# A change to a kernel

A Trainium2 kernel in Tile. Each change is traced through the code before it is run; then its result is given, and at the end why.

## The inputs

From the reference program:

~~~python
kernel_name = 'mk_sandwich_d4_jaxref_r8_61e971'
~~~

The reference program's inputs, by name, type and shape:

~~~text
L0_attn_x: float32 [8, 512, 128]
L0_attn_Wq: float32 [128, 128]
L0_attn_Wk: float32 [128, 128]
L0_attn_Wv: float32 [128, 128]
L0_ffn_W_r: float32 [128, 128]
L0_ffn_W_k: float32 [128, 128]
L0_ffn_W_v: float32 [128, 128]
L0_ffn_mu_r: float32 [128]
L0_ffn_mu_k: float32 [128]
L1_attn_t_k: float32 [128, 128]
L1_attn_t_v: float32 [128, 128]
L1_attn_t_q: float32 [128, 128]
L1_attn_W1: float32 [32, 128]
L1_attn_b1: float32 [32]
L1_attn_W2: float32 [128, 32]
L1_attn_b2: float32 [128]
L1_ffn_w_switch: float32 [128, 8]
L1_ffn_b_switch: float32 [8]
L1_ffn_w1: float32 [8, 128, 512]
L1_ffn_b1: float32 [8, 512]
L1_ffn_w2: float32 [8, 512, 128]
L1_ffn_b2: float32 [8, 128]
L2_attn_W_qkv: float32 [384, 128]
L2_ffn_gate_w: float32 [8, 128]
L2_ffn_ln_w: float32 [128]
L2_ffn_ln_b: float32 [128]
L2_ffn_fc1s: float32 [8, 512, 128]
L2_ffn_b1s: float32 [8, 512]
L2_ffn_fc2s: float32 [8, 128, 512]
L2_ffn_b2s: float32 [8, 128]
L3_attn_Wqkv: float32 [384, 128]
L3_attn_bqkv: float32 [384]
L3_attn_Wout: float32 [128, 128]
L3_attn_bout: float32 [128]
L3_ffn_W1: float32 [4, 128, 512]
L3_ffn_b1: float32 [4, 512]
L3_ffn_W2: float32 [4, 512, 128]
L3_ffn_b2: float32 [4, 128]
L3_ffn_Wu: float32 [128, 1]
L3_ffn_bu: float32 [1]
~~~

## The kernel

This version passes the check below. Parts that the changes do not touch are left out, as marked.

~~~python
from contextlib import ExitStack, contextmanager
import concourse.bass as bass
import concourse.tile as tile
from concourse import mybir
from concourse._compat import with_exitstack
F32 = mybir.dt.float32
I32 = mybir.dt.int32
AF = mybir.ActivationFunctionType
ALU = mybir.AluOpType
AX = mybir.AxisListType
PSUM = bass.MemoryType.PSUM
DRAM = bass.MemoryType.DRAM
P = 128
B = 8
S = 512
D = 128
NJ = S // P
NT = B * NJ
T = B * S
NE = 8
# ... lines 21 to 49 left out
class Ctx:
    def __init__(self, es: ExitStack, tc: tile.TileContext, consts: bass.AP):
# ... lines 52 to 56 left out
        self.dram = pool("dram", 1, space=DRAM)
        self.c = self.keep.tile([P, C_ALL], F32, name="consts_sb", tag="consts_sb")
        nc.sync.dma_start(self.c, consts)
        self.ident = self.c[:, C_ID : C_ID + P]
        self.triu = self.c[:, C_TRIU : C_TRIU + P]
        self.ones = self.keep.tile([P, P], F32, name="ones", tag="ones")
        nc.vector.memset(self.ones, 1.0)
        self.mhalf = self.keep.tile([P, 8], F32, name="mhalf", tag="mhalf")
        nc.vector.memset(self.mhalf, -0.5)
        self.x = [self.keep.tile([P, NJ, D], F32, name=f"x{b}", tag=f"x{b}") for b in range(B)]
# ... lines 67 to 74 stand in the diff
    def layer(self, name, ring=0):
        self.side = bass.opposite_side(self.side)
        self.ring = ring
        self.turn = 0
        with ExitStack() as es:
            self.w = es.enter_context(self.tc.tile_pool(name=name, bufs=2, side=self.side))
            self.ps = es.enter_context(self.tc.tile_pool(name=name + "_ps", bufs=2, space=PSUM))
            if ring:
                es.enter_context(self.tc.manual_schedule())
            yield
    def bank(self, name):
        self.turn += 1
        return self.ps.tile([P, 512], F32, name=name, tag=f"bank{self.turn % self.ring}", bufs=1)
    def tr(self, name):
        return self.bank(name) if self.ring else self.ps.tile([P, 512], F32, name=name, tag="tr")
    def big(self, name):
        return self.ps.tile([P, 2, 512], F32, name=name, tag="s")
    def acc(self, name):
        return self.bank(name) if self.ring else self.ps.tile([P, 512], F32, name=name, tag="o")
    def work(self, shape, name, bufs=2, dtype=F32):
        return self.w.tile(shape, dtype, name=name, tag=name, bufs=bufs)
    def common(self, shape, name, bufs=2, dtype=F32):
        return self.shared.tile(shape, dtype, name=name, tag=name, bufs=bufs)
    def const(self, shape, name, dtype=F32):
        return self.home.tile(shape, dtype, name=name, tag=name)
    def transposed(self, w, name, out=None):
        nc = self.nc
# ... lines 102 to 108 stand in the diff
        for at in range(0, k, 4):
            m = min(4, k - at)
            t = self.tr("wtr")
            for i in range(m):
                nc.tensor.transpose(t[:cols, i * n : (i + 1) * n], raw[:, at + i, :], self.ident[:n, :n])
            nc.vector.tensor_copy(out[:, at * n : (at + m) * n], t[:cols, : m * n])
        return out
    def row(self, v, name):
        t = self.const([P, v.shape[0]], name)
        self.nc.sync.dma_start(t, v.partition_broadcast(P))
        return t
# ... lines 120 to 126 stand in the diff
        for i in range(f // P):
            nc.tensor.transpose(t[:, i * n : (i + 1) * n], raw[:, i * P : (i + 1) * P], self.ident[:n, :n])
        nc.vector.tensor_copy(out.rearrange("p f e -> p (f e)"), t[:, : f // P * n])
        return out
    def stats(self, src):
        nc = self.nc
        st = self.common([P, NJ, 6], "ln_st", bufs=6)
        mv = self.common([P, NJ, 2], "ln_mv", bufs=6)
# ... lines 135 to 140 left out
        rs = self.common([P, NJ], "ln_rs", bufs=6)
        nc.gpsimd.tensor_tensor(rs, ve, self.mhalf[:, :NJ], ALU.pow)
        return mv, rs
    def norm(self, dst, src):
        mv, rs = self.stats(src)
        for j in range(NJ):
            self.nc.vector.tensor_scalar(
# ... lines 148 to 167 stand in the diff
        t = self.tr("flip")
        for j in range(NJ):
            self.nc.tensor.transpose(t[:, j * P : (j + 1) * P], src[:, j, :], self.ident)
# ... lines 171 to 181 stand in the diff
        self.bulk = []
    def add(self, gen):
        self.first.append(gen)
    def add_bulk(self, gen):
        self.bulk.append(gen)
    def step(self, queue, gen):
        try:
            self.credit -= next(gen) or 0.0
        except StopIteration:
            queue.remove(gen)
# ... lines 192 to 197 stand in the diff
    def shorten(self, n):
        while len(self.bulk) > n:
            self.step(self.bulk, self.bulk[0])
    def drain(self, gen=None):
        if gen is not None:
            while gen in self.first:
                self.step(self.first, gen)
# ... lines 205 to 207 left out
class Attention:
    NPAD = 5
    LEAD = 6
    def __init__(self, cx: Ctx):
        self.cx = cx
        self.pads = []
        for i in range(self.NPAD):
            ts = [cx.const([P, NJ, 4, 32], f"pad_{w}{i}") for w in "qkv"]
            for w, t in zip("qkv", ts):
                cx.nc.gpsimd.memset(t, 0.0)
                if w != "q":
                    cx.nc.gpsimd.memset(t[:, :, :, 8:9], 1.0)
            self.pads.append(ts)
    def flipped(self, pad, name):
        cx, nc = self.cx, self.cx.nc
# ... lines 223 to 229 stand in the diff
        nc = self.cx.nc
        qp, kp, vp = self.pads[n % self.NPAD]
        nc.gpsimd.memset(qp[:, :, :, 8:9], 0.0)
        nc.gpsimd.tensor_copy(qp[:, :, :, 0:8], q)
        nc.gpsimd.tensor_copy(kp[:, :, :, 0:8], k)
        nc.gpsimd.tensor_copy(vp[:, :, :, 0:8], v)
    def run(self, n_calls, load, dst, done, scale, bg):
        cx, nc = self.cx, self.cx.nc
        total = NJ * n_calls
        qt, kt, qm, es, os, ots = {}, {}, {}, {}, {}, {}
        def score(g, h):
            n, c = divmod(g, NJ)
            qp = self.pads[n % self.NPAD][0]
            r = slice(32 * h, 32 * h + 32)
            s = cx.bank("at_s")
            nc.tensor.matmul(s, qt[n][r, c * P : (c + 1) * P], kt[n][r, :], start=True, stop=True)
            nc.vector.tensor_reduce(qp[:, c, h, 8:9], s, AX.X, ALU.max, negate=True)
        def weigh(g, h):
            n, c = divmod(g, NJ)
            r = slice(32 * h, 32 * h + 32)
# ... lines 250 to 256 stand in the diff
            if c == 0:
                os[n] = cx.ps.tile([P, S], F32, name="at_o", tag="o", bufs=1)
            vp = self.pads[n % self.NPAD][2]
            e = es.pop(g)
# ... lines 261 to 281 left out
        for g in range(-self.LEAD - 8, total + 2):
# ... lines 283 to 310 left out
            n, c = divmod(g - 1, NJ)
            if c == NJ - 1 and 0 <= n < n_calls:
                finish(n)
# ... lines 314 to 333 stand in the diff
            sb = cx.work([P, 3, D], "l0_qkv")
            nc.scalar.copy(sb.rearrange("p i d -> p (i d)"), ps[:, : 3 * D])
# ... lines 336 to 346 stand in the diff
        qkv = cx.work([P, 3, 4, 32], "l0_in", bufs=3)
        src = scratch[b, j].rearrange("i (h t) (u f) -> i (t u) h f", h=4, u=4)
        for i in range(3):
            nc.sync.dma_start(qkv[:, i], src[i])
        return [qkv[:, i].rearrange("p h (c d) -> p c h d", c=NJ) for i in range(3)]
    def dst(n):
        outs[n] = cx.work([P, 4, NJ, 8], "l0_out", bufs=3)
        return outs[n].rearrange("p h c d -> p c h d")
    def done(n):
        b, j = divmod(n, NJ)
        if j == 0:
            ys[b] = cx.work([P, NJ, D], "l0_y")
        dr = cx.dram.tile([P, D], F32, name=f"l0_o_{b}_{j}", tag=f"l0_o_{b}_{j}")
        nc.sync.dma_start(
            dr.rearrange("(h t) (u f) -> (t u) h f", h=4, u=4), outs.pop(n).rearrange("p h c d -> p h (c d)")
# ... lines 362 to 591 stand in the diff
    top = cx.work([P, n, 1], name + "_top")
    nc.vector.tensor_reduce(top, logits, AX.X, ALU.max)
    ex = cx.work([P, n, NE], name + "_ex")
    nc.vector.tensor_sub(ex, logits, top.to_broadcast([P, n, NE]))
    nc.scalar.activation(ex, ex, AF.Exp)
# ... lines 597 to 600 left out
def listed(cx: Ctx, name, sel, cap):
# ... lines 602 to 606 left out
    for half in range(2):
        ps = cx.acc(name + "_pre_ps")
# ... lines 609 to 619 left out
        first = cx.work([P, 1], name + "_first")
        nc.vector.tensor_copy(first, xs[:, 0:1])
        last = cx.work([P, 1], name + "_last")
# ... lines 623 to 629 left out
        for q in range(4):
            e = 4 * half + q
            r = slice(32 * q, 32 * q + 32)
            for s in range(ns):
                gs = cx.acc(name + "_row_ps")
# ... lines 635 to 648 left out
def gather(nc, dst, table, idx):
    nc.gpsimd.indirect_dma_start(
        out=dst,
        out_offset=None,
# ... lines 653 to 687 stand in the diff
    nc.vector.tensor_mul(scale, scale, pmax)
    eq = cx.work([P, NT, NE], "l1f_eq")
    e8 = cx.c[:, C_E8 : C_E8 + NE].unsqueeze(1).to_broadcast([P, NT, NE])
    nc.vector.tensor_tensor(eq, logits, top.to_broadcast([P, NT, NE]), ALU.is_equal)
    nc.vector.tensor_mul(eq, eq, e8)
    best = cx.work([P, NT, 1], "l1f_best")
# ... lines 694 to 700 left out
    for e in range(NE):
# ... lines 702 to 710 left out
        xt = cx.work([D, cap], "l1f_xT")
        nc.vector.tensor_copy(xt, t[:, :cap])
        ht = cx.work([P, NF, cap], "l1f_hT")
# ... lines 714 to 741 left out
def l2_attn(cx: Ctx, W_qkv):
    nc = cx.nc
    H = 16
    A = D + H
# ... lines 746 to 750 left out
    for b in range(B):
        _, xt = cx.normed_flipped(b)
# ... lines 753 to 760 left out
        sq = cx.work([P, NJ, 2 * D], "l2a_sq")
# ... lines 762 to 771 left out
    for b in range(B):
        sp, vo = qks[b], vos[b]
        nc.scalar.activation(sp, sp, AF.Ln, bias=1.0)
        kv = cx.acc("l2a_kv_ps")
# ... lines 776 to 780 left out
        qt = cx.work([P, S], "l2a_qT")
# ... lines 782 to 799 left out
def l2_ffn(cx: Ctx, gate_w, ln_w, ln_b, fc1s, b1s, fc2s, b2s):
    nc = cx.nc
    F = 512
    NF = F // P
    cap = T // NE
    ns = cap // P
    R = D + NE
# ... lines 807 to 810 left out
    b2b = cx.row(b2s.rearrange("e d -> (e d)"), "w2f_b2")
    table = cx.dram.tile([T, R], F32, name="l2f_x", tag="l2f_x")
    summed = cx.dram.tile([T, D], F32, name="l2f_out", tag="l2f_out")
    by_tile = lambda t, b: t[b * S : (b + 1) * S, :].rearrange("(j p) d -> p j d", p=P)
    score = cx.work([P, NE, NT], "l2f_score", bufs=1)
    for b in range(B):
        xn, xt = cx.normed_flipped(b)
        nc.sync.dma_start(by_tile(summed, b), xn)
        ps = cx.acc("l2f_log_ps")
# ... lines 820 to 823 left out
        logits = cx.work([P, NJ, NE], "l2f_logits")
        nc.vector.tensor_copy(logits, ps[:, : NJ * NE].rearrange("p (j e) -> p j e", j=NJ))
        _, ex, inv = softmax_parts(cx, "l2f", logits)
# ... lines 827 to 840 left out
        ps = cx.acc("l2f_count_ps")
# ... lines 842 to 868 left out
    step = 1
# ... lines 870 to 884 left out
    for e in range(NE):
# ... lines 886 to 900 left out
        xt = cx.work([D, cap], "l2f_xT")
        nc.vector.tensor_copy(xt, t)
        ht = cx.work([P, NF, cap], "l2f_hT")
# ... lines 904 to 929 left out
def l3(cx: Ctx, at: Attention, ffn, Wqkv, bqkv, Wout, bout):
    nc = cx.nc
    H = 16
    G = H // 4
    w = cx.transposed(Wqkv, "w3a")
    wo = cx.transposed(Wout, "w3a_o")
    bb = cx.row(bqkv, "w3a_b")
    bo = cx.row(bout, "w3a_bo")
    rope = cx.c[:, C_ROPE : C_ROPE + NJ * 16].rearrange("p (j c d) -> p j c d", j=NJ, c=2)
# ... lines 939 to 947 stand in the diff
        v = vs[b] = cx.work([P, NJ, D], "l3_v")
# ... lines 949 to 955 stand in the diff
            cos = rope[:, j, 0, :].unsqueeze(1).to_broadcast([P, 2 * H, 8])
            lo = rope[:, j, 1, 0:4].unsqueeze(1).to_broadcast([P, 2 * H, 4])
            hi = rope[:, j, 1, 4:8].unsqueeze(1).to_broadcast([P, 2 * H, 4])
            nc.gpsimd.tensor_mul(qk[:, j], r, cos)
            u = cx.work([P, 2 * H, 8], "l3_u")
# ... lines 961 to 967 stand in the diff
            bg.drain(projects[b])
            if b + 1 < B:
                projects[b + 1] = project(b + 1)
                bg.add(projects[b + 1])
        v4 = vs[b].rearrange("p j (h d) -> p j h d", d=8)
        h = slice(4 * g, 4 * g + 4)
        k = slice(H + 4 * g, H + 4 * g + 4)
        return qks[b][:, :, h, :], qks[b][:, :, k, :], v4[:, :, h, :]
    def dst(n):
# ... lines 977 to 984 left out
    def residual(b):
        yield
        ot = cx.work([P, S], "l3_oT", bufs=1)
        cx.flip(ot, os.pop(b))
        yield 0.5
        ps = cx.acc("l3_out_ps")
# ... lines 991 to 1002 stand in the diff
    projects[0] = project(0)
    bg.add(projects[0])
    ffn.load()
    at.run(B * G, load, dst, done, 8.0**-0.5, bg)
class L3Ffn:
    E, F = 4, 512
    NF = F // P
    def __init__(self, cx: Ctx, W1, b1, W2, b2, Wu, bu, out):
        self.cx = cx
        self.args = W1, b1, W2, b2, Wu, bu
        self.out = out
    def load(self):
        cx, nc = self.cx, self.cx.nc
        E, F, NF = self.E, self.F, self.NF
        W1, b1, W2, b2, Wu, bu = self.args
        self.wu = cx.const([D, 1], "w3f_u")
        nc.sync.dma_start(self.wu, Wu)
        self.nbu = cx.row(bu, "w3f_bu")
        self.b2 = cx.const([E, D], "w3f_b2")
        nc.sync.dma_start(self.b2, b2)
        self.raw_b1 = cx.const([E, F], "w3f_b1raw")
        nc.sync.dma_start(self.raw_b1, b1)
        self.b1c = None
        self.w1 = cx.const([D, E, F], "w3f_1")
        nc.sync.dma_start(self.w1, W1.rearrange("e d f -> d e f"))
        self.w2 = cx.const([P, E, NF, D], "w3f_2")
        for e in range(E):
            nc.sync.dma_start(self.w2[:, e], W2[e].rearrange("(f p) d -> p f d", p=P))
    def head(self, b, bg):
        cx, nc = self.cx, self.cx.nc
        E, F, NF = self.E, self.F, self.NF
# ... lines 1034 to 1046 left out
        xn = cx.work([P, NJ, D], "l3f_xn", bufs=1)
        yield from cx.norm_pieces(xn, cx.x[b])
        xt = cx.work([P, S], "l3f_xT")
        cx.flip(xt, xn)
        yield 0.5
        ps = cx.bank("l3f_u_ps")
# ... lines 1053 to 1072 left out
        ps = cx.bank("l3f_b2_ps")
        for j in range(NJ):
            js = slice(j * P, (j + 1) * P)
# ... lines 1076 to 1080 left out
    def body(self, b, bg, xt, wt, o):
        cx, nc = self.cx, self.cx.nc
        E, NF = self.E, self.NF
        hts = {}
        def hidden(e, f):
            if f == 0:
                hts[e] = cx.work([P, NF, S], "l3f_hT")
            hp = cx.bank("l3f_h_ps")
            nc.tensor.matmul(hp, self.w1[:, e, f * P : (f + 1) * P], xt, start=True, stop=True)
            nc.scalar.activation(hts[e][:, f], hp, AF.Relu, bias=self.b1c[:, f, e : e + 1])
        def result(e, j):
            js = slice(j * P, (j + 1) * P)
# ... lines 1093 to 1112 left out
        cx, nc = self.cx, self.cx.nc
# ... lines 1114 to 1118 left out
def kernel_body(ctx: ExitStack, tc: tile.TileContext, a: dict, out: bass.AP):
    cx = Ctx(ctx, tc, a["consts"])
    nc = tc.nc
    for b in range(B):
# ... lines 1123 to 1146 stand in the diff
    p = np.arange(P)
    c[:, C_ID : C_ID + P] = np.eye(P)
    c[:, C_TRIU : C_TRIU + P] = p[:, None] <= p[None, :]
    same = (p[:, None] // 8) == (p[None, :] // 8)
# ... lines 1151 to 1176 left out
def kernel(**inputs):
# ... lines 1178 to 1183 left out
    args = {
# ... lines 1185 to 1192 left out
~~~

## The check

Each version is built for the chip and then run in the instruction-level simulator with its race detector on. The run must end, and the outputs must be finite and agree with the reference within bounds. A version can fail by a data race, a semaphore race, a deadlock, NaN or inf, wrong values, a read of memory that it has not written, or a refusal by the build. The simulator fills memory that was never written with NaN and refuses most reads of bytes that still belong to an earlier tile. Tile gives a tile its slot at its first write; tiles of one tag take their slots in the order in which the code first writes them, while other ready work may be reordered; a deadlock over slots is found when the kernel is built.

## Change 1, to the kernel above

~~~diff
--- before.py
+++ after.py
@@ -67,8 +67,8 @@
         self.side = "left"
         self.home = self.keep
     @contextmanager
-    def between(self):
-        with self.tc.tile_pool(name="between", bufs=1) as self.home:
+    def phase(self, name):
+        with self.tc.tile_pool(name=name, bufs=1) as self.home:
             yield
         self.home = self.keep
     @contextmanager
@@ -102,7 +102,7 @@
         rows, cols = w.shape
         n = min(rows, P)
         k = rows // n
-        raw = self.common([P, 3 * P], "raw", bufs=3)[:n, : k * cols].rearrange("p (k c) -> p k c", k=k)
+        raw = self.work([P, 3 * P], "raw", bufs=3)[:n, : k * cols].rearrange("p (k c) -> p k c", k=k)
         nc.sync.dma_start(raw, w.rearrange("(k p) c -> p k c", p=n))
         if out is None:
             out = self.const([cols, rows], name)
@@ -120,7 +120,7 @@
     def columns(self, v, name):
         nc = self.nc
         n, f = v.shape
-        raw = self.common([NE, f], "raw_b")[:n]
+        raw = self.work([NE, f], "raw_b")[:n]
         nc.sync.dma_start(raw, v)
         out = self.const([P, f // P, n], name)
         t = self.tr("col")
@@ -148,20 +148,23 @@
                 dst[:, j, :], src[:, j, :], mv[:, j, 0:1], rs[:, j : j + 1], ALU.subtract, ALU.mult
             )
     def norm_pieces(self, dst, src):
+        nc = self.nc
         mv, rs = self.stats(src)
+        yield 1.6
         yield
-        yield
-        for j in range(NJ):
-            self.nc.vector.tensor_scalar(
-                dst[:, j, :], src[:, j, :], mv[:, j, 0:1], rs[:, j : j + 1], ALU.subtract, ALU.mult
+        off = self.common([P, NJ], "ln_off", bufs=6)
+        nc.vector.scalar_tensor_tensor(off, mv[:, :, 0], -1.0, rs, ALU.mult, ALU.mult)
+        for j in range(NJ):
+            nc.scalar.activation(
+                dst[:, j, :], src[:, j, :], AF.Identity, bias=off[:, j : j + 1], scale=rs[:, j : j + 1]
             )
-        yield
+        yield 0.5
     def add_norm(self, b, src):
-        t = self.common([P, NJ, D], "ln_out")
+        t = self.work([P, NJ, D], "ln_out")
         self.norm(t, src)
         self.nc.gpsimd.tensor_add(self.x[b], self.x[b], t)
     def normed(self, b, bufs=2):
-        xn = self.common([P, NJ, D], "xn", bufs=bufs)
+        xn = self.work([P, NJ, D], "xn", bufs=bufs)
         self.norm(xn, self.x[b])
         return xn
     def flip(self, dst, src):
@@ -171,11 +174,11 @@
         self.nc.scalar.copy(dst, t)
     def normed_flipped(self, b):
         xn = self.normed(b)
-        xt = self.common([P, S], "xnT")
+        xt = self.work([P, S], "xnT")
         self.flip(xt, xn)
         return xn, xt
 class Background:
-    def __init__(self, share=0.0):
+    def __init__(self, share):
         self.share = share
         self.credit = 0.0
         self.first = []
@@ -192,6 +195,10 @@
     def pull(self):
         self.credit = min(self.credit + self.share, 2 * self.share)
         for gen in list(self.first):
+            if self.credit <= 0.0:
+                break
+            self.first.remove(gen)
+            self.first.append(gen)
             self.step(self.first, gen)
         while self.bulk and self.credit > 0.0:
             self.step(self.bulk, self.bulk[0])
@@ -223,7 +230,7 @@
         t = cx.bank(name + "_ps")
         for c in range(NJ):
             nc.tensor.transpose(t[:, c * P : (c + 1) * P], pad[:, c].rearrange("p h d -> p (h d)"), cx.ident)
-        out = cx.work([P, S], name, bufs=4)
+        out = cx.work([P, S], name, bufs=4 if name == "at_k" else 2)
         nc.scalar.copy(out, t)
         return out
     def fill(self, n, q, k, v):
@@ -250,7 +257,7 @@
             s = cx.bank("at_st")
             nc.tensor.matmul(s, kt[n][r, c * P : (c + 1) * P], qm[n][r, :], start=True, stop=True)
             if g not in es:
-                es[g] = cx.work([P, 4, S], "at_e", bufs=3)
+                es[g] = cx.work([P, 4, S], "at_e", bufs=2)
             nc.scalar.activation(es[g][:, h, :], s, AF.Exp, scale=scale)
         def total_up(g):
             n, c = divmod(g, NJ)
@@ -314,20 +321,20 @@
             if is_s or is_t:
                 bg.pull()
         bg.drain()
-def l0_attn(cx: Ctx, at: Attention, Wq, Wk, Wv):
+def l0(cx: Ctx, at: Attention, Wq, Wk, Wv, mix, learn):
     nc = cx.nc
     wt = cx.const([D, 3, D], "w0")
     for i, w in enumerate((Wq, Wk, Wv)):
         cx.transposed(w, f"w0_{i}", wt[:, i, :])
     wt = wt.rearrange("p i d -> p (i d)")
-    xns, scratch, ys, outs, projects = {}, {}, {}, {}, {}
-    bg = Background()
+    xns, scratch, ys, outs, projects, finished = {}, {}, {}, {}, {}, []
+    bg = Background(1.6)
     def project(b):
         xn = xns[b] = cx.work([P, NJ, D], "l0_xn", bufs=4)
         yield from cx.norm_pieces(xn, cx.x[b])
-        xt = cx.common([P, S], "xnT")
+        xt = cx.work([P, S], "l0_xnT", bufs=1)
         cx.flip(xt, xn)
-        yield
+        yield 0.5
         for j in range(NJ):
             ps = cx.acc("l0_qkv_ps")
             nc.tensor.matmul(ps[:, : 3 * D], xt[:, j * P : (j + 1) * P], wt, start=True, stop=True)
@@ -336,11 +343,14 @@
             dr = cx.dram.tile([3, P, D], F32, name=f"l0_qkv_{b}_{j}", tag=f"l0_qkv_{b}_{j}")
             nc.sync.dma_start(dr.rearrange("i p d -> p i d"), sb)
             scratch[b, j] = dr
-            yield
+            yield 0.9
     def load(n):
         b, j = divmod(n, NJ)
         if j == 0:
             bg.drain(projects[b])
+            if b == 0:
+                bg.add(mix.load())
+                bg.add(learn.load())
             if b + 1 < B:
                 projects[b + 1] = project(b + 1)
                 bg.add(projects[b + 1])
@@ -362,230 +372,360 @@
         )
         nc.sync.dma_start(ys[b][:, j, :], dr)
         if j == NJ - 1:
-            bg.add(residual(b))
+            finished.append(b)
+    def residuals():
+        for b in range(B):
+            while b not in finished:
+                yield
+            for _ in range(6):
+                yield
+            yield from residual(b)
+            mix.ready.append(b)
     def residual(b):
         y, xn = ys.pop(b), xns.pop(b)
-        for _ in range(6):
-            yield
         nc.gpsimd.tensor_add(y, y, xn)
         yield
         st = cx.work([P, 6], "l0_st")
         nc.vector.bn_stats(st, y.rearrange("p j d -> p (j d)"))
         mv = cx.work([P, 2], "l0_mv")
         nc.vector.bn_aggr(mv, st)
-        yield
+        yield 0.8
         ps = cx.acc("l0_mean_ps")
         nc.tensor.matmul(ps[:, 0:1], cx.ones, mv[:, 0:1], start=True, stop=True)
-        yield
         mean = cx.work([P, 1], "l0_mean")
         nc.vector.tensor_scalar_mul(mean, ps[:, 0:1], 1.0 / P)
         dev = cx.work([P, 1], "l0_dev")
         nc.vector.tensor_sub(dev, mv[:, 0:1], mean)
         var = cx.work([P, 1], "l0_var")
         nc.vector.scalar_tensor_tensor(var, dev, dev, mv[:, 1:2], ALU.mult, ALU.add)
-        yield
+        yield 0.4
         ps = cx.acc("l0_var_ps")
         nc.tensor.matmul(ps[:, 0:1], cx.ones, var, start=True, stop=True)
-        yield
         ve = cx.work([P, 1], "l0_ve")
         nc.vector.tensor_scalar(ve, ps[:, 0:1], 1.0 / P, EPS, ALU.mult, ALU.add)
         rs = cx.work([P, 1], "l0_rs")
         nc.gpsimd.tensor_tensor(rs, ve, cx.mhalf[:, 0:1], ALU.pow)
-        yield
+        yield 0.2
         nc.vector.tensor_scalar(y, y, mean, rs, ALU.subtract, ALU.mult)
-        yield
-        t = cx.common([P, NJ, D], "ln_out")
+        yield 0.7
+        t = cx.work([P, NJ, D], "l0_ln", bufs=1)
         yield from cx.norm_pieces(t, y)
         nc.gpsimd.tensor_add(cx.x[b], cx.x[b], t)
+        yield
     projects[0] = project(0)
     bg.add(projects[0])
+    for chain in (residuals(), mix.chain(learn), learn.chain(), learn.serve_chain()):
+        bg.add(chain)
     at.run(B * NJ, load, dst, done, 1.0, bg)
-def l0_ffn(cx: Ctx, W_r, W_k, W_v, mu_r, mu_k):
-    nc = cx.nc
-    wr, wk, wv = (cx.transposed(w, f"w0f_{i}") for i, w in enumerate((W_r, W_k, W_v)))
-    mu = cx.const([D, 2], "mu")
-    nc.sync.dma_start(mu[:, 0:1], mu_r.rearrange("(d o) -> d o", o=1))
-    nc.sync.dma_start(mu[:, 1:2], mu_k.rearrange("(d o) -> d o", o=1))
-    nu = cx.const([D, 2], "nu")
-    nc.vector.tensor_scalar(nu, mu, -1.0, 1.0, ALU.mult, ALU.add)
-    for b in range(B):
-        xn = cx.normed(b)
-        xt = cx.work([P, S + 1], "l0f_xT")
-        nc.vector.memset(xt[:, 0:1], 0.0)
+class Mix:
+    def __init__(self, cx: Ctx, W_r, W_k, W_v, mu_r, mu_k):
+        self.cx = cx
+        self.args = W_r, W_k, W_v, mu_r, mu_k
+        self.ready = []
+    def chain(self, learn):
+        for b in range(B):
+            while b not in self.ready:
+                yield
+            yield from self.batch(b)
+            learn.ready.append(b)
+    def load(self):
+        cx, nc = self.cx, self.cx.nc
+        W_r, W_k, W_v, mu_r, mu_k = self.args
+        self.mu = cx.const([D, 2], "mu")
+        nc.sync.dma_start(self.mu[:, 0:1], mu_r.rearrange("(d o) -> d o", o=1))
+        nc.sync.dma_start(self.mu[:, 1:2], mu_k.rearrange("(d o) -> d o", o=1))
+        raws = []
+        for i, w in enumerate((W_r, W_k, W_v)):
+            raws.append(cx.work([P, D], f"l0f_raw{i}", bufs=1))
+            nc.sync.dma_start(raws[-1], w)
+        self.nu = cx.const([D, 2], "nu")
+        yield
+        yield
+        yield
+        nc.vector.tensor_scalar(self.nu, self.mu, -1.0, 1.0, ALU.mult, ALU.add)
+        t = cx.bank("l0f_w_ps")
+        for i in range(3):
+            nc.tensor.transpose(t[:, i * P : (i + 1) * P], raws[i], cx.ident)
+        w = cx.const([P, 3, P], "w0f")
+        nc.scalar.copy(w[:, 0:2, :].rearrange("p i d -> p (i d)"), t[:, : 2 * P])
+        nc.scalar.mul(w[:, 2, :], t[:, 2 * P : 3 * P], 0.5)
+        self.wr, self.wk, self.wv = (w[:, i, :] for i in range(3))
+        yield 0.4
+    def batch(self, b):
+        cx, nc = self.cx, self.cx.nc
+        mu, nu = self.mu, self.nu
+        xn = cx.work([P, NJ, D], "l0f_t")
+        yield from cx.norm_pieces(xn, cx.x[b])
+        xt = cx.work([P, S + 1], "l0f_xT", bufs=1)
+        nc.gpsimd.memset(xt[:, 0:1], 0.0)
         cx.flip(xt[:, 1:], xn)
+        yield 0.5
         mixed = []
         for i in range(2):
-            t = cx.work([P, S], f"l0f_prev{i}")
-            nc.vector.tensor_scalar_mul(t, xt[:, 0:S], nu[:, i : i + 1])
-            m = cx.work([P, S], f"l0f_mix{i}")
-            nc.vector.scalar_tensor_tensor(m, xt[:, 1:], mu[:, i : i + 1], t, ALU.mult, ALU.add)
+            m = cx.work([P, S], f"l0f_mix{i}", bufs=1)
+            nc.vector.tensor_scalar_mul(m, xt[:, 0:S], nu[:, i : i + 1])
+            nc.vector.scalar_tensor_tensor(m, xt[:, 1:], mu[:, i : i + 1], m, ALU.mult, ALU.add)
             mixed.append(m)
+            yield 1.0
         xr, xk = mixed
-        rp = cx.acc("l0f_r_ps")
+        kp = cx.bank("l0f_k_ps")
+        nc.tensor.matmul(kp, self.wk, xk, start=True, stop=True)
+        k = cx.work([P, S], "l0f_k", bufs=1)
+        nc.scalar.activation(k, kp, AF.Relu)
+        yield 0.9
+        nc.scalar.activation(k, k, AF.Square)
+        rp = cx.bank("l0f_r_ps")
         for j in range(NJ):
             js = slice(j * P, (j + 1) * P)
-            nc.tensor.matmul(rp[:, js], xr[:, js], wr, start=True, stop=True)
-        r = cx.work([P, S], "l0f_r")
-        nc.scalar.activation(r, rp, AF.Sigmoid)
-        kp = cx.acc("l0f_k_ps")
-        nc.tensor.matmul(kp, wk, xk, start=True, stop=True)
-        k = cx.work([P, S], "l0f_k")
-        nc.scalar.activation(k, kp, AF.Relu)
-        k2 = cx.work([P, S], "l0f_k2")
-        nc.vector.tensor_mul(k2, k, k)
-        vp = cx.acc("l0f_v_ps")
+            nc.tensor.matmul(rp[:, js], xr[:, js], self.wr, start=True, stop=True)
+        r = cx.work([P, S], "l0f_r", bufs=1)
+        nc.scalar.activation(r, rp, AF.Tanh, scale=0.5)
+        yield 0.9
+        vp = cx.bank("l0f_v_ps")
         for j in range(NJ):
             js = slice(j * P, (j + 1) * P)
-            nc.tensor.matmul(vp[:, js], k2[:, js], wv, start=True, stop=True)
-        o = cx.work([P, NJ, D], "l0f_o")
-        nc.vector.tensor_mul(o.rearrange("p j d -> p (j d)"), r, vp)
-        cx.add_norm(b, o)
-def l1_attn(cx: Ctx, t_k, t_v, t_q, W1, b1, W2, b2):
-    nc = cx.nc
+            nc.tensor.matmul(vp[:, js], k[:, js], self.wv, start=True, stop=True)
+        o = cx.work([P, NJ, D], "l0f_t")
+        nc.vector.scalar_tensor_tensor(o.rearrange("p j d -> p (j d)"), r, 1.0, vp, ALU.add, ALU.mult)
+        yield 0.9
+        t = cx.work([P, NJ, D], "l0f_t")
+        yield from cx.norm_pieces(t, o)
+        nc.gpsimd.tensor_add(cx.x[b], cx.x[b], t)
+        yield
+class Learn:
     H = 32
-    LR = 0.001
-    step = -LR * 2.0 / (S * D)
-    tk, tv, tq = (cx.transposed(w, f"w1a_{i}") for i, w in enumerate((t_k, t_v, t_q)))
-    ntv = cx.const([D, D], "w1a_ntv")
-    nc.vector.tensor_scalar_mul(ntv, tv, -1.0)
-    w1t = cx.transposed(W1, "w1a_w1t")
-    w2t = cx.transposed(W2, "w1a_w2t")
-    w2 = cx.const([D, H], "w1a_w2")
-    nc.sync.dma_start(w2, W2)
-    b1b = cx.row(b1, "w1a_b1")
-    b2b = cx.row(b2, "w1a_b2")
-    xts, after = [], []
-    for b in range(B):
-        xn = cx.normed(b)
-        xt = cx.work([P, S], f"l1a_xT{b}", bufs=1)
-        cx.flip(xt, xn)
-        xts.append(xt)
-    def erf_and_density(a):
-        w = lambda n: cx.work([P, NJ * H], "l1a_" + n)
-        c, x2, p, q = w("c"), w("x2"), w("p"), w("q")
+    RATE = -0.001 * 2.0 / (S * D)
+    def __init__(self, cx: Ctx, route, t_k, t_v, t_q, W1, b1, W2, b2):
+        self.cx = cx
+        self.route = route
+        self.args = t_k, t_v, t_q, W1, b1, W2, b2
+        self.ready = []
+        self.results = {}
+        self.loaded = False
+    def load(self):
+        cx, nc = self.cx, self.cx.nc
+        H = self.H
+        t_k, t_v, t_q, W1, b1, W2, b2 = self.args
+        raw = lambda name, shape: cx.work(shape, "l1a_raw_" + name, bufs=1)
+        k, v, q = (raw(n, [P, D]) for n in "kvq")
+        for t, w in ((k, t_k), (v, t_v), (q, t_q)):
+            nc.sync.dma_start(t, w)
+        w1 = raw("w1", [H, P])
+        nc.sync.dma_start(w1, W1)
+        self.w2 = cx.work([P, H], "l1a_w2")
+        nc.sync.dma_start(self.w2, W2)
+        self.bias = cx.work([P, D + H], "l1a_bias")
+        nc.sync.dma_start(self.bias[:, :D], b2.partition_broadcast(P))
+        nc.sync.dma_start(self.bias[:, D:], b1.partition_broadcast(P))
+        for _ in range(4):
+            yield
+        kv = raw("kv", [P, D])
+        nc.gpsimd.tensor_sub(kv, k, v)
+        yield
+        yield
+        t = cx.bank("l1a_w_ps")
+        nc.tensor.transpose(t[:, 0:P], kv, cx.ident)
+        nc.tensor.transpose(t[:, P : 2 * P], q, cx.ident)
+        nc.tensor.transpose(t[:H, 2 * P : 3 * P], self.w2, cx.ident)
+        nc.tensor.transpose(t[:, 3 * P : 3 * P + H], w1, cx.ident[:H, :H])
+        self.kvt = cx.const([P, D], "w1a_kvT")
+        self.qt = cx.const([P, D], "w1a_qT")
+        self.w2t = cx.work([H, D], "l1a_w2t")
+        w1t = raw("w1t", [P, H])
+        for i, (o, n) in enumerate(((self.kvt, D), (self.qt, D), (self.w2t, D), (w1t, H))):
+            nc.scalar.copy(o, t[: o.shape[0], i * P : i * P + n])
+        yield 0.6
+        t = cx.bank("l1a_kk_ps")
+        nc.tensor.matmul(t[:, 0:P], k, k, start=True, stop=True)
+        nc.tensor.matmul(t[:, P : 2 * P], k, q, start=True, stop=True)
+        nc.tensor.matmul(t[:, 2 * P : 2 * P + H], k, w1t, start=True, stop=True)
+        nc.tensor.matmul(t[:, 2 * P + H : 2 * P + 2 * H], q, w1t, start=True, stop=True)
+        self.kk = cx.const([P, 2, D], "w1a_kk")
+        nc.scalar.copy(self.kk.rearrange("p i d -> p (i d)"), t[:, : 2 * P])
+        self.a = cx.work([P, 2, H], "l1a_A")
+        nc.scalar.copy(self.a.rearrange("p i h -> p (i h)"), t[:, 2 * P : 2 * P + 2 * H])
+        self.loaded = True
+        yield 0.8
+    def chain(self):
+        while not self.loaded:
+            yield
+        last = None
+        for b in range(B + 1):
+            while b < B and b not in self.ready:
+                yield
+            last = yield from self.step(b, last)
+    def step(self, b, last):
+        cx, nc = self.cx, self.cx.nc
+        H = self.H
+        Q = NJ * H
+        learns, serves = b < B, b > 0
+        here = slice(0, Q)
+        cols = slice(0 if learns else Q, 2 * Q if serves else Q)
+        n = cols.stop - cols.start
+        bias, a2, w2, w2t = self.bias, self.a, self.w2, self.w2t
+        block = lambda j: slice(j * P, (j + 1) * P)
+        xn = xt = None
+        if learns:
+            xn = cx.work([P, NJ, D], "l1a_xn", bufs=1)
+            yield from cx.norm_pieces(xn, cx.x[b])
+            xt = cx.work([P, S], "l1a_xT")
+            cx.flip(xt, xn)
+            yield 0.5
+        ps = cx.bank("l1a_a_ps")
+        for i, src in ((0, xt), (1, last)):
+            for j in range(NJ if src is not None else 0):
+                at = i * Q + j * H
+                nc.tensor.matmul(ps[:, at : at + H], src[:, block(j)], a2[:, i, :], start=True, stop=True)
+        tile_of = lambda name, bufs=1: cx.work([P, 2 * Q], "l1a_" + name, bufs=bufs)[:, cols]
+        a = tile_of("a")
+        nc.vector.tensor_add(
+            a.rearrange("p (j h) -> p j h", h=H),
+            ps[:, cols].rearrange("p (j h) -> p j h", h=H),
+            bias[:, D:].unsqueeze(1).to_broadcast([P, n // H, H]),
+        )
+        if learns:
+            sq, ex = (cx.work([P, Q], "l1a_" + m, bufs=1) for m in ("sq", "ex"))
+            nc.scalar.activation(sq, a[:, here], AF.Square)
+            nc.scalar.activation(ex, sq, AF.Exp, scale=-0.5)
+        yield 1.6
+        c, x2, p, q = (tile_of(m) for m in ("c", "x2", "p", "q"))
         nc.vector.tensor_scalar(c, a, 0.7071067811865476, 4.0, ALU.mult, ALU.min)
         nc.vector.tensor_scalar_max(c, c, -4.0)
         nc.vector.tensor_mul(x2, c, c)
+        yield 1.2
         nc.vector.tensor_scalar_mul(p, x2, ERF_A[0])
         for v in ERF_A[1:-1]:
             nc.vector.scalar_tensor_tensor(p, p, v, x2, ALU.add, ALU.mult)
         nc.vector.scalar_tensor_tensor(p, p, ERF_A[-1], c, ALU.add, ALU.mult)
+        yield 2.2
         nc.vector.tensor_scalar_mul(q, x2, ERF_B[0])
         for v in ERF_B[1:-1]:
             nc.vector.scalar_tensor_tensor(q, q, v, x2, ALU.add, ALU.mult)
         nc.vector.tensor_scalar_add(q, q, ERF_B[-1])
+        yield 1.4
         nc.vector.reciprocal(q, q)
+        yield 1.7
         nc.vector.tensor_mul(p, p, q)
-        phi = w("phi")
+        phi, h = tile_of("phi"), tile_of("h", 2)
         nc.vector.tensor_scalar(phi, p, 0.5, 0.5, ALU.mult, ALU.add)
-        sq, ex = w("sq"), w("ex")
-        nc.scalar.activation(sq, a, AF.Square)
-        nc.scalar.activation(ex, sq, AF.Exp, scale=-0.5)
-        g = w("g")
-        nc.vector.scalar_tensor_tensor(g, ex, 0.3989422804014327, a, ALU.mult, ALU.mult)
-        nc.vector.tensor_add(g, g, phi)
-        return phi, g
-    def hidden(name, zt, w1t, b1b):
-        ps = cx.acc(name + "_a_ps")
+        nc.vector.tensor_mul(h, a, phi)
+        yield 0.9
+        hts = []
+        for i in range(n // Q):
+            t = cx.bank("l1a_hT_ps")
+            for j in range(NJ):
+                at = i * Q + j * H
+                nc.tensor.transpose(t[:H, block(j)], h[:, at : at + H], cx.ident)
+            hts.append(cx.work([H, S], "l1a_hT"))
+            nc.scalar.copy(hts[-1], t[:H, :])
+        if learns:
+            g = cx.work([P, NJ, H], "l1a_g", bufs=1)
+            gf = g.rearrange("p j h -> p (j h)")
+            nc.vector.scalar_tensor_tensor(gf, ex, 0.3989422804014327, a[:, here], ALU.mult, ALU.mult)
+            nc.vector.tensor_add(gf, gf, phi[:, here])
+        yield 1.1
+        def second(name, src, w, hid):
+            ps = cx.bank(name)
+            for j in range(NJ):
+                nc.tensor.matmul(ps[:, block(j)], src[:, block(j)], w, start=True, stop=False)
+                nc.tensor.matmul(ps[:, block(j)], hid[:, block(j)], w2t, start=False, stop=True)
+            return ps.rearrange("p (j d) -> p j d", j=NJ)
+        wide = bias[:, :D].unsqueeze(1).to_broadcast([P, NJ, D])
+        if serves:
+            while self.results:
+                yield
+            ps = second("l1q_r_ps", last, self.qt, hts[-1])
+            o = cx.work([P, NJ, D], "l1q_o", bufs=1)
+            nc.vector.tensor_add(o, ps, wide)
+            self.results[b - 1] = o
+            yield 1.4
+        if not learns:
+            return None
+        ps = second("l1a_r_ps", xt, self.kvt, hts[0])
+        ed = cx.work([P, NJ, D + H], "l1a_ed", bufs=1)
+        nc.vector.tensor_add(ed[:, :, :D], ps, wide)
+        yield 1.4
+        et = cx.work([P, S], "l1a_eT", bufs=1)
+        cx.flip(et, ed[:, :, :D])
+        yield 0.5
+        ps = cx.bank("l1a_d_ps")
+        for j in range(NJ):
+            nc.tensor.matmul(ps[:, j * H : (j + 1) * H], et[:, block(j)], w2, start=True, stop=True)
+        nc.vector.tensor_mul(ed[:, :, D:], ps[:, :Q].rearrange("p (j h) -> p j h", h=H), g)
+        yield 0.8
+        gp = cx.bank("l1a_g_ps")
+        h3 = h[:, here].rearrange("p (j h) -> p j h", h=H)
+        for j in range(NJ):
+            nc.tensor.matmul(gp[:H, :D], h3[:, j, :], ed[:, j, :D], start=(j == 0), stop=(j == NJ - 1))
+        gs = slice(D, D + H)
+        for j in range(NJ):
+            nc.tensor.matmul(gp[:, gs], xn[:, j, :], ed[:, j, D:], start=(j == 0), stop=(j == NJ - 1))
+        bs = slice(D + H, 2 * D + 2 * H)
+        for j in range(NJ):
+            nc.tensor.matmul(gp[:, bs], cx.ones, ed[:, j, :], start=(j == 0), stop=(j == NJ - 1))
+        gsb = cx.work([P, H], "l1a_G")
+        nc.scalar.mul(gsb, gp[:, gs], self.RATE)
+        self.w2t = cx.work([H, D], "l1a_w2t")
+        nc.vector.scalar_tensor_tensor(self.w2t, gp[:H, :D], self.RATE, w2t, ALU.mult, ALU.add)
+        self.bias = cx.work([P, D + H], "l1a_bias")
+        nc.vector.scalar_tensor_tensor(self.bias, gp[:, bs], self.RATE, bias, ALU.mult, ALU.add)
+        yield 2.8
+        t = cx.bank("l1a_up_ps")
+        for i in range(2):
+            nc.tensor.matmul(t[:, i * H : (i + 1) * H], self.kk[:, i, :], gsb, start=True, stop=True)
+        nc.tensor.transpose(t[:, P : P + H], self.w2t, cx.ident[:H, :H])
+        self.a = cx.work([P, 2, H], "l1a_A")
+        af = lambda t: t.rearrange("p i h -> p (i h)")
+        nc.vector.tensor_add(af(self.a), af(a2), t[:, : 2 * H])
+        self.w2 = cx.work([P, H], "l1a_w2")
+        nc.scalar.copy(self.w2, t[:, P : P + H])
+        yield 0.6
+        return xt
+    def serve_chain(self):
+        for b in range(B):
+            while b not in self.results:
+                yield
+            yield from self.served(b, self.results[b])
+    def served(self, b, o):
+        cx, nc = self.cx, self.cx.nc
+        t = cx.work([P, NJ, D], "l1q_ln", bufs=1)
+        yield from cx.norm_pieces(t, o)
+        del self.results[b]
+        nc.gpsimd.tensor_add(cx.x[b], cx.x[b], t)
+        yield
+        yield from self.route.batch(b)
+class Route:
+    def __init__(self, cx: Ctx, w_switch, b_switch):
+        nc = cx.nc
+        self.cx = cx
+        self.w = cx.const([D, NE], "w1f_sw")
+        nc.sync.dma_start(self.w, w_switch)
+        self.bias = cx.row(b_switch, "w1f_bsw")
+        self.table = cx.dram.tile([T, D], F32, name="l1f_x", tag="l1f_x")
+        self.moved = cx.dram.tile([T, D], F32, name="l1f_out", tag="l1f_out")
+        self.logits = cx.const([P, NT, NE], "l1f_logits")
+    def by_tile(self, t, b):
+        return t[b * S : (b + 1) * S, :].rearrange("(j p) d -> p j d", p=P)
+    def batch(self, b):
+        cx, nc = self.cx, self.cx.nc
+        xn = cx.work([P, NJ, D], "l1f_xn", bufs=1)
+        yield from cx.norm_pieces(xn, cx.x[b])
+        nc.sync.dma_start(self.by_tile(self.table, b), xn)
+        nc.sync.dma_start(self.by_tile(self.moved, b), xn)
+        xt = cx.work([P, S], "l1f_xnT", bufs=1)
+        cx.flip(xt, xn)
+        yield 0.5
+        ps = cx.acc("l1f_log_ps")
         for j in range(NJ):
             nc.tensor.matmul(
-                ps[:, j * H : (j + 1) * H], zt[:, j * P : (j + 1) * P], w1t, start=True, stop=True
+                ps[:, j * NE : (j + 1) * NE], xt[:, j * P : (j + 1) * P], self.w, start=True, stop=True
             )
-        a = cx.work([P, NJ, H], name + "_a")
         nc.vector.tensor_add(
-            a,
-            ps[:, : NJ * H].rearrange("p (j h) -> p j h", j=NJ),
-            b1b.unsqueeze(1).to_broadcast([P, NJ, H]),
+            self.logits[:, b * NJ : (b + 1) * NJ, :],
+            ps[:, : NJ * NE].rearrange("p (j e) -> p j e", j=NJ),
+            self.bias.unsqueeze(1).to_broadcast([P, NJ, NE]),
         )
-        return a.rearrange("p j h -> p (j h)")
-    def second(name, h, w2t):
-        t = cx.tr(name + "_hT_ps")
-        for j in range(NJ):
-            nc.tensor.transpose(t[:H, j * P : (j + 1) * P], h[:, j * H : (j + 1) * H], cx.ident)
-        ht = cx.work([H, S], name + "_hT")
-        nc.scalar.copy(ht, t[:H, :])
-        ps = cx.acc(name + "_r_ps")
-        for j in range(NJ):
-            js = slice(j * P, (j + 1) * P)
-            nc.tensor.matmul(ps[:, js], ht[:, js], w2t, start=True, stop=True)
-        return ps
-    def by_token(ps, xt, *ws):
-        for j in range(NJ):
-            js = slice(j * P, (j + 1) * P)
-            for i, w in enumerate(ws):
-                nc.tensor.matmul(ps[:, js], xt[:, js], w, start=(i == 0), stop=(i == len(ws) - 1))
-    for b in range(B):
-        xt = xts[b]
-        zb = cx.big("l1a_z_ps")
-        by_token(zb[:, 0], xt, tk)
-        by_token(zb[:, 1], xt, tk, ntv)
-        z = cx.work([P, S], "l1a_z")
-        nc.scalar.copy(z, zb[:, 0])
-        zy = cx.work([P, NJ, D], "l1a_zy")
-        nc.scalar.copy(zy.rearrange("p j d -> p (j d)"), zb[:, 1])
-        ztp = cx.big("l1a_zT_ps")
-        nc.tensor.matmul(ztp[:, 0], tk, xt, start=True, stop=True)
-        zt = cx.work([P, S], "l1a_zT")
-        nc.scalar.copy(zt, ztp[:, 0])
-        nc.gpsimd.tensor_add(zy, zy, b2b.unsqueeze(1).to_broadcast([P, NJ, D]))
-        a = hidden("l1a", zt, w1t, b1b)
-        phi, g = erf_and_density(a)
-        h = cx.work([P, NJ * H], "l1a_h")
-        nc.vector.tensor_mul(h, a, phi)
-        rp = second("l1a", h, w2t)
-        e = cx.work([P, S], "l1a_e")
-        nc.vector.tensor_add(e, rp, zy.rearrange("p j d -> p (j d)"))
-        et = cx.work([P, S], "l1a_eT")
-        cx.flip(et, e.rearrange("p (j d) -> p j d", j=NJ))
-        dp = cx.acc("l1a_d_ps")
-        for j in range(NJ):
-            nc.tensor.matmul(
-                dp[:, j * H : (j + 1) * H], et[:, j * P : (j + 1) * P], w2, start=True, stop=True
-            )
-        da = cx.work([P, NJ * H], "l1a_da")
-        nc.vector.tensor_mul(da, dp[:, : NJ * H], g)
-        gp = cx.acc("l1a_g_ps")
-        old = dict(w1t=w1t, w2=w2, w2t=w2t, b1b=b1b, b2b=b2b)
-        new = {}
-        at = 0
-        grads = (
-            ("w2", lambda j: e[:, j * P : (j + 1) * P], lambda j: h[:, j * H : (j + 1) * H], D, H),
-            ("w2t", lambda j: h[:, j * H : (j + 1) * H], lambda j: e[:, j * P : (j + 1) * P], H, D),
-            ("b2b", lambda j: cx.ones, lambda j: e[:, j * P : (j + 1) * P], P, D),
-            ("w1t", lambda j: z[:, j * P : (j + 1) * P], lambda j: da[:, j * H : (j + 1) * H], D, H),
-            ("b1b", lambda j: cx.ones, lambda j: da[:, j * H : (j + 1) * H], P, H),
-        )
-        places = {}
-        for name, left, right, m, n in grads:
-            places[name] = gp[:m, at : at + n]
-            for j in range(NJ):
-                nc.tensor.matmul(places[name], left(j), right(j), start=(j == 0), stop=(j == NJ - 1))
-            at += n
-        for name, _, _, m, n in grads:
-            t = cx.work([m, n], f"l1a_{name}{b}", bufs=1)
-            nc.vector.scalar_tensor_tensor(t, places[name], step, old[name], ALU.mult, ALU.add)
-            new[name] = t
-        w1t, w2, w2t, b1b, b2b = (new[n] for n in ("w1t", "w2", "w2t", "b1b", "b2b"))
-        after.append((w1t, w2t, b1b, b2b))
-    for b in range(B):
-        xt = xts[b]
-        w1t, w2t, b1b, b2b = after[b]
-        ps = cx.big("l1a_q_ps")
-        by_token(ps[:, 0], xt, tq)
-        nc.tensor.matmul(ps[:, 1], tq, xt, start=True, stop=True)
-        zq = cx.work([P, NJ, D], "l1a_zq")
-        nc.vector.tensor_add(
-            zq, ps[:, 0].rearrange("p (j d) -> p j d", j=NJ), b2b.unsqueeze(1).to_broadcast([P, NJ, D])
-        )
-        zqt = cx.work([P, S], "l1a_zqT")
-        nc.scalar.copy(zqt, ps[:, 1])
-        a = hidden("l1q", zqt, w1t, b1b)
-        h = cx.work([P, NJ * H], "l1q_h")
-        nc.scalar.activation(h, a, AF.Gelu)
-        rp = second("l1q", h, w2t)
-        o = cx.work([P, NJ, D], "l1q_o")
-        nc.vector.tensor_add(o.rearrange("p j d -> p (j d)"), rp, zq.rearrange("p j d -> p (j d)"))
-        cx.add_norm(b, o)
+        yield 0.8
 def softmax_parts(cx: Ctx, name, logits):
     nc = cx.nc
     n = logits.shape[1]
@@ -653,35 +793,16 @@
         in_=table,
         in_offset=bass.IndirectOffsetOnAxis(ap=idx, axis=0),
     )
-def l1_ffn(cx: Ctx, w_switch, b_switch, w1, b1, w2, b2):
+def l1_ffn(cx: Ctx, route, w1, b1, w2, b2):
     nc = cx.nc
     F = 512
     NF = F // P
     cap = T // NE // 2
     ns = cap // P
-    wsw = cx.const([D, NE], "w1f_sw")
-    nc.sync.dma_start(wsw, w_switch)
-    bsw = cx.row(b_switch, "w1f_bsw")
     b1c = cx.columns(b1, "w1f_b1")
     b2b = cx.row(b2.rearrange("e d -> (e d)"), "w1f_b2")
-    table = cx.dram.tile([T, D], F32, name="l1f_x", tag="l1f_x")
-    moved = cx.dram.tile([T, D], F32, name="l1f_out", tag="l1f_out")
-    by_tile = lambda t, b: t[b * S : (b + 1) * S, :].rearrange("(j p) d -> p j d", p=P)
-    logits = cx.work([P, NT, NE], "l1f_logits", bufs=1)
-    for b in range(B):
-        xn, xt = cx.normed_flipped(b)
-        nc.sync.dma_start(by_tile(table, b), xn)
-        nc.sync.dma_start(by_tile(moved, b), xn)
-        ps = cx.acc("l1f_log_ps")
-        for j in range(NJ):
-            nc.tensor.matmul(
-                ps[:, j * NE : (j + 1) * NE], xt[:, j * P : (j + 1) * P], wsw, start=True, stop=True
-            )
-        nc.vector.tensor_add(
-            logits[:, b * NJ : (b + 1) * NJ, :],
-            ps[:, : NJ * NE].rearrange("p (j e) -> p j e", j=NJ),
-            bsw.unsqueeze(1).to_broadcast([P, NJ, NE]),
-        )
+    table, moved, logits = route.table, route.moved, route.logits
+    by_tile = route.by_tile
     top, _, pmax = softmax_parts(cx, "l1f", logits)
     scale = cx.work([P, NT, 1], "l1f_scale", bufs=1)
     nc.vector.reciprocal(scale, pmax)
@@ -939,9 +1060,9 @@
     qks, vs, os, projects = {}, {}, {}, {}
     bg = Background(1.25)
     def project(b):
-        xn = cx.common([P, NJ, D], "xn")
+        xn = cx.work([P, NJ, D], "xn")
         yield from cx.norm_pieces(xn, cx.x[b])
-        xt = cx.common([P, S], "xnT")
+        xt = cx.work([P, S], "xnT")
         cx.flip(xt, xn)
         yield
         qk = qks[b] = cx.work([P, NJ, 2 * H, 8], "l3_qk")
@@ -949,7 +1070,6 @@
         for j in range(NJ):
             ps = cx.acc("l3_qkv_ps")
             nc.tensor.matmul(ps[:, : 3 * D], xt[:, j * P : (j + 1) * P], w, start=True, stop=True)
-            yield
             r = cx.work([P, 2 * H, 8], "l3_r")
             nc.vector.tensor_add(r.rearrange("p h d -> p (h d)"), ps[:, : 2 * D], bb[:, : 2 * D])
             nc.vector.tensor_add(v[:, j, :], ps[:, 2 * D : 3 * D], bb[:, 2 * D :])
@@ -961,7 +1081,7 @@
             nc.vector.tensor_mul(u[:, :, 0:4], r[:, :, 4:8], lo)
             nc.vector.tensor_mul(u[:, :, 4:8], r[:, :, 0:4], hi)
             nc.gpsimd.tensor_add(qk[:, j], qk[:, j], u)
-            yield
+            yield 1.5
     def load(n):
         b, g = divmod(n, G)
         if g == 0:
@@ -991,12 +1111,11 @@
         for j in range(NJ):
             js = slice(j * P, (j + 1) * P)
             nc.tensor.matmul(ps[:, js], ot[:, js], wo, start=True, stop=True)
-        yield 1.1
         y = cx.work([P, NJ, D], "l3_y", bufs=1)
         nc.vector.tensor_add(
             y, ps.rearrange("p (j d) -> p j d", j=NJ), bo.unsqueeze(1).to_broadcast([P, NJ, D])
         )
-        t = cx.common([P, NJ, D], "ln_out")
+        t = cx.work([P, NJ, D], "ln_out")
         yield from cx.norm_pieces(t, y)
         nc.gpsimd.tensor_add(cx.x[b], cx.x[b], t)
         bg.add(ffn.head(b, bg))
@@ -1123,24 +1242,21 @@
         nc.sync.dma_start(cx.x[b], a["L0_attn_x"][b].rearrange("(j p) d -> p j d", p=P))
     at = Attention(cx)
     of = lambda layer, *names: [a[f"{layer}_{n}"] for n in names]
-    ffn = L3Ffn(cx, *of("L3_ffn", "W1", "b1", "W2", "b2", "Wu", "bu"), out)
-    runs = (
-        lambda: l0_attn(cx, at, *of("L0_attn", "Wq", "Wk", "Wv")),
-        lambda: l0_ffn(cx, *of("L0_ffn", "W_r", "W_k", "W_v", "mu_r", "mu_k")),
-        lambda: l1_attn(cx, *of("L1_attn", "t_k", "t_v", "t_q", "W1", "b1", "W2", "b2")),
-        lambda: l1_ffn(cx, *of("L1_ffn", "w_switch", "b_switch", "w1", "b1", "w2", "b2")),
-        lambda: l2_attn(cx, *of("L2_attn", "W_qkv")),
-        lambda: l2_ffn(cx, *of("L2_ffn", "gate_w", "ln_w", "ln_b", "fc1s", "b1s", "fc2s", "b2s")),
-        lambda: l3(cx, at, ffn, *of("L3_attn", "Wqkv", "bqkv", "Wout", "bout")),
-    )
-    with cx.layer("layer0", ring=7):
-        runs[0]()
-    with cx.between():
-        for n in range(1, 6):
-            with cx.layer(f"layer{n}"):
-                runs[n]()
-    with cx.layer("layer6", ring=7):
-        runs[6]()
+    route = Route(cx, *of("L1_ffn", "w_switch", "b_switch"))
+    with cx.phase("first"), cx.layer("layers0to3", ring=7):
+        mix = Mix(cx, *of("L0_ffn", "W_r", "W_k", "W_v", "mu_r", "mu_k"))
+        learn = Learn(cx, route, *of("L1_attn", "t_k", "t_v", "t_q", "W1", "b1", "W2", "b2"))
+        l0(cx, at, *of("L0_attn", "Wq", "Wk", "Wv"), mix, learn)
+    with cx.phase("second"):
+        with cx.layer("layer3"):
+            l1_ffn(cx, route, *of("L1_ffn", "w1", "b1", "w2", "b2"))
+        with cx.layer("layer4"):
+            l2_attn(cx, *of("L2_attn", "W_qkv"))
+        with cx.layer("layer5"):
+            l2_ffn(cx, *of("L2_ffn", "gate_w", "ln_w", "ln_b", "fc1s", "b1s", "fc2s", "b2s"))
+    with cx.phase("third"), cx.layer("layers6to7", ring=7):
+        ffn = L3Ffn(cx, *of("L3_ffn", "W1", "b1", "W2", "b2", "Wu", "bu"), out)
+        l3(cx, at, ffn, *of("L3_attn", "Wqkv", "bqkv", "Wout", "bout"))
 def _constants():
     import numpy as np
     c = np.zeros((P, C_ALL), np.float32)
~~~

### Trace

1. Hunks in order.
- `between` becomes `phase(name)`, which sets `home`.
- `raw`, `raw_b`, `ln_out`, `xn` and `xnT` move from `common` to the layer pool `work`.
- `norm_pieces` gets an `ln_off` tag and ScalarE Identity.
- `Background.pull` stops at zero credit and rotates `first`.
- `at_q`-like tags drop to 2 slots and `at_e` to 2.
- `l0` adds chains `residuals`, `mix.chain`, `learn.chain` and `serve_chain`.
- `Mix` and `Learn` replace two layer functions, and `Route` takes over the first part of `l1_ffn`.
- `l1_ffn` takes `route`; `l3` loses some yields; `kernel_body` is regrouped.

2. Pools. Does any tile outlive its pool? `Route(cx, ...)` runs before any phase, so `home` is `keep`. Its `w`, `bias` and `logits` therefore survive into `l1_ffn`, and `table` and `moved` sit in `cx.dram`. `Mix.load` and `Learn.load` call `const` inside phase "first". All their readers are generators that `at.run` drains inside the same `with`. Sides: `side` starts "left", so the layers go right, left, right, left, right. Each phase opens on the default side and encloses its layers, so the nesting is a stack.

3. `norm_pieces`. `off = mv * -1.0 * rs` on [P, NJ], then `scale=rs`, `bias=off` gives (x - mean)·rs. Scale and bias as [P, 1] pointers are operands that the Trainium skill's ScalarE page allows. Do six slots of `ln_mv` and `ln_rs` suffice in a fixed order? The two tiles are held over two yields. Five chains can be open: project, residuals, mix, learn, serve. Rotation moves each stepped generator to the end, so during two rounds each other chain reaches at most about one new `stats`; serve needs several steps between its two. `drain(projects[b])` adds one norm. That is at most six in a row.

4. PSUM ring. Seven one-bank tags plus `at_o` make eight. Does a new generator hold a bank over a yield? `l0f_k_ps`, `l0f_r_ps` and `l0f_v_ps` are each read before the next yield. So are `l1a_a_ps`, `l1a_hT_ps`, `l1a_d_ps`, `l1a_g_ps` and `l1a_up_ps`. `second` returns `ps`, and the add follows at once; the `while self.results: yield` stands before the call. The old yields after `l0_mean_ps` are removed. No bank is held.

5. Accumulation groups in `gp`. Columns are 0:128, 128:160 and 160:320, at most 512. The three groups run one after another, so a later `start` clears bits only of finished groups, and the data stays, by the Trainium skill's PSUM page. In `second`, each block does start, then accumulate, before the next block starts. Closed.

6. Learn's algebra. `a2[:,0]` = kᵀ·W1ᵀ, from `matmul(t[...], k, w1t)`, equals the old tk·w1t. The old w1t gradient is t_k·xᵀ·da, so A changes by kᵀk·G with G = xᵀda: `kk[:,0]` is kᵀk. For the query, the needed matrix is qᵀk. `kk[:,1]` is kᵀq, used as the stationary operand, so its transpose qᵀk results. `kvt` = (k - v)ᵀ replaces tk plus ntv. Bias order is [b2, b1], and `ed` is [e, da], so the `bs` columns match. `RATE` is the old step.

7. Trips of `step`. Q = 128.
- b=0: cols 0:128, `last` None, one hT.
- b=3: cols 0:256; the second half uses `last` = xt of batch 2 with the weights after batch 2, as the old `after[b]` did.
- b=8: cols 128:256, `ps[:, 128:256]` is written by i=1, `h` is already sliced, `hts[-1]` is the only one, and it returns None.

No unwritten column is read. In `erf` the GELU becomes a·phi, and the same polynomial already passes for the training side.

8. Slots.
- `l1a_xT` has 2: xt(b+1) takes the slot of xt(b-1), last read in step b's `second`.
- `l1a_w2t`, `l1a_bias`, `l1a_A` and `l1a_w2` have 2, old and new only.
- `l0f_t` has 2: xn, o, t; t takes xn's slot after the flip, and the next xn takes o's after the norm.
- `l1q_o` has 1: the next is allocated only once `del self.results[b]` has run, after o's last reader.

Can `l0_y` (2) or `l0_xn` (4) be requested before residual(b) has issued its reads? `ys[b+2]` comes at done(4b+8), five calls after done(4b+3). Background cost per batch is roughly 6 + 4 + 10 + 20 + 6 = 46 against 16 chunks of two pulls at 1.6. One of the two pulls is in lines left out; the margin, about 51 against 46, is narrow and stays the softest point.

9. Mix. `m` is written, then read and rewritten elementwise at the same addresses by VectorE; `xt[:,0:1]` is memset for each batch and `flip` writes the other 512 columns. sigmoid(r) = 0.5(tanh(r/2)+1), with the 0.5 placed in `w[:,2]`; `(r + 1.0) * vp` agrees. `k` is squared in place before the v matmul. Values hold. One PSUM operand in each VectorE instruction; GpSimd touches only SBUF.

10. Order of `x[b]`. `residual(b)` adds before `mix.ready.append(b)`; `batch` adds before `learn.ready.append(b)`; `served(b)` adds after step b+1 stored the result, long after step b's norm read. `Route.batch` follows within the same generator. Program order gives Tile the dependences.

11. Can spinning chains hang the build? `pull` steps every chain in rotation, and credit grows at each call, so progress is sure there. `drain(gen)` steps only a project, which depends on no other chain. The tail of plain `drain()` is left out; if it stepped only `first[0]`, a waiting chain would spin for ever. The printed lines do not decide this.

12. Attention slots. `at_k` stays 4, the query tags drop to 2, and `at_e` to 2. `es.pop(g)` happens one chunk behind by `divmod(g - 1, NJ)`, so two live tiles suffice. The query tiles' schedule is partly left out; they are flipped two or three chunks ahead and read in a call's four chunks.

13. Space, roughly: layer pool near 128 KiB, phase 5, keep about 51 (pads 30, x 16), against 208. Not close to the limit.

14. Weighing. No definite fault appears in values, banks or names. The riskiest new access is `l1q_o`'s single slot shared by two chains, closed by `while self.results:` before the allocation. The remaining risk is a deadlock from the unseen `drain` tail or tight slots. A pass is forecast.

Verdict before the run: it passes the check (chance of passing: 77 in 100).

### Result

The version passed the check. It also gave the right result on a Trainium2 chip.

## Why change 1 passed

A near version deadlocked:

~~~text
DeadlockException: Deadlock detected!
Tile at_s_2315 (needed by I-2316, InstMatmult from kernel.py::252) is waiting for a slot of tag 'bank5' of pool 'layers0to3_ps' (bufs=1); all of that tag's slots are held by l0_mean_ps_2279.
If the tiles on a line above must be live at the same time, raise bufs= for their tag or give some of them another tag.
  line 1313, in kernel: with tile.TileContext(nc) as tc:
~~~

From that version to this one (the hunks that bear on the fault; 10 others are left out):

~~~diff
--- before.py
+++ after.py
@@ -393,5 +393,4 @@
         ps = cx.acc("l0_mean_ps")
         nc.tensor.matmul(ps[:, 0:1], cx.ones, mv[:, 0:1], start=True, stop=True)
-        yield 0.3
         mean = cx.work([P, 1], "l0_mean")
         nc.vector.tensor_scalar_mul(mean, ps[:, 0:1], 1.0 / P)
@@ -403,5 +402,4 @@
         ps = cx.acc("l0_var_ps")
         nc.tensor.matmul(ps[:, 0:1], cx.ones, var, start=True, stop=True)
-        yield 0.3
         ve = cx.work([P, 1], "l0_ve")
         nc.vector.tensor_scalar(ve, ps[:, 0:1], 1.0 / P, EPS, ALU.mult, ALU.add)
@@ -488,8 +486,7 @@
             js = slice(j * P, (j + 1) * P)
             nc.tensor.matmul(vp[:, js], k[:, js], self.wv, start=True, stop=True)
-        yield 0.9
         o = cx.work([P, NJ, D], "l0f_t")
         nc.vector.scalar_tensor_tensor(o.rearrange("p j d -> p (j d)"), r, 1.0, vp, ALU.add, ALU.mult)
-        yield 0.7
+        yield 0.9
         t = cx.work([P, NJ, D], "l0f_t")
         yield from cx.norm_pieces(t, o)
@@ -582,5 +577,4 @@
                 at = i * Q + j * H
                 nc.tensor.matmul(ps[:, at : at + H], src[:, block(j)], a2[:, i, :], start=True, stop=True)
-        yield 1.6
         tile_of = lambda name, bufs=1: cx.work([P, 2 * Q], "l1a_" + name, bufs=bufs)[:, cols]
         a = tile_of("a")
@@ -594,4 +588,5 @@
             nc.scalar.activation(sq, a[:, here], AF.Square)
             nc.scalar.activation(ex, sq, AF.Exp, scale=-0.5)
+        yield 1.6
         c, x2, p, q = (tile_of(m) for m in ("c", "x2", "p", "q"))
         nc.vector.tensor_scalar(c, a, 0.7071067811865476, 4.0, ALU.mult, ALU.min)
@@ -1077,5 +1071,4 @@
             ps = cx.acc("l3_qkv_ps")
             nc.tensor.matmul(ps[:, : 3 * D], xt[:, j * P : (j + 1) * P], w, start=True, stop=True)
-            yield
             r = cx.work([P, 2 * H, 8], "l3_r")
             nc.vector.tensor_add(r.rearrange("p h d -> p (h d)"), ps[:, : 2 * D], bb[:, : 2 * D])
@@ -1119,5 +1112,4 @@
             js = slice(j * P, (j + 1) * P)
             nc.tensor.matmul(ps[:, js], ot[:, js], wo, start=True, stop=True)
-        yield 1.1
         y = cx.work([P, NJ, D], "l3_y", bufs=1)
         nc.vector.tensor_add(
~~~

The easiest place to break was the seven-bank ring. `bank` hands out `bank{self.turn % self.ring}` with `bufs=1`, so every seventh call returns to the same tag. A tile that is still unread when its tag comes round blocks the ring.

The new `pull`, and the added chains that take banks from the same ring, make that easier to reach. `if self.credit <= 0.0: break` can leave a chain unstepped while attention goes on taking banks. The old `pull` stepped each generator in `first` on every call. That bounded the wait, and so likely protected the old yields after `l0_mean_ps`.

The near version has `yield 0.3` between the `l0_mean_ps` matmul and `nc.vector.tensor_scalar_mul(mean, ps[:, 0:1], 1.0 / P)`. Its message says that `at_s_2315`, needed by I-2316, waits for `bank5`, which `l0_mean_ps_2279` holds. The likely cycle is that the score comes earlier in the `manual_schedule` order than the read that would free the bank.

In the passing version the reader follows the matmul with no yield between. The same holds after `l0_var_ps`, `l0f_v_ps`, `l1a_a_ps`, `l3_qkv_ps` and `l3_out_ps`. The rule comes from the code's ring and the message. Which of the yields other than the mean's would also deadlock was not run.

The trace in hindsight. The forecast was right, and step 4 decided it: it asked whether a generator holds a bank over a yield and found the removed yields after `l0_mean_ps`. It did not say why such a yield had become dangerous under the credit `break`. Step 14 ranked the single slot of `l1q_o` as riskiest, while the near run points to the ring.

Recounts hold: 46 units per batch, five calls from done(4b+3) to done(4b+8), 320 columns in `gp`.

Steps 8, 11 and 12 rested partly on left-out lines; in step 12 the timing of `es.pop(g)` was inferred from the `finish` line. The pass settles these doubts: the `drain` tail ends, and the slots of `l0_y`, `at_e` and the query tags suffice.

To carry over. When generators share a ring of one-slot PSUM tags and a change lets the dispatcher skip some of them, check that each bank's last reader is issued before the next yield, or count the bank calls that can come before it.
